# A change to a kernel

A Trainium2 kernel in raw Bass. Each change is traced through the code before it is run; then its result is given, and at the end why.

## The inputs

From the reference program:

~~~python
kernel_name = 'mk_hybrid_d1_jaxref_r8_9e6b59'
~~~

The reference program's inputs, by name, type and shape:

~~~text
L0_attn_a_x: float32 [8, 256, 256]
L0_attn_a_w_qkv: float32 [256, 768]
L0_attn_a_w_out: float32 [256, 256]
L0_attn_a_q_gain: float32 [16]
L0_attn_b_key: float32 [2, 256, 256]
L0_attn_b_value: float32 [2, 256, 256]
L0_attn_b_Wqkv: float32 [768, 256]
L0_attn_b_Wproj: float32 [256, 256]
L0_attn_b_bproj: float32 [256]
L0_ffn_router_w: float32 [256, 64]
L0_ffn_router_bias: float32 [64]
L0_ffn_wg: float32 [64, 256, 64]
L0_ffn_wu: float32 [64, 256, 64]
L0_ffn_wd: float32 [64, 64, 256]
L0_ffn_swg: float32 [2, 256, 256]
L0_ffn_swu: float32 [2, 256, 256]
L0_ffn_swd: float32 [2, 256, 256]
~~~

## The kernel

This version passes the check below. Parts that the changes do not touch are left out, as marked.

~~~python
from contextlib import ExitStack
import numpy as np
import concourse.bass as bass
from concourse import mybir
F32 = mybir.dt.float32
BF16 = mybir.dt.bfloat16
I32 = mybir.dt.int32
U32 = mybir.dt.uint32
ALU = mybir.AluOpType
ACT = mybir.ActivationFunctionType
AX = mybir.AxisListType
P = 128
B, S, D = 8, 256, 256
NT = B * S // P
TB = S // P
GT = 4
GROUPS = NT // GT
KC = D // P
H, HD = 16, 16
VW = 32
E, FF, K = 64, 64, 4
# ... lines 22 to 26 left out
NTILE = B * S * K // P + E
SLOTS = NTILE * P
EPS_LN, EPS_UNIT = 1e-5, 1e-6
GRING = 2 * TB * K
# ... lines 31 to 36 left out
        self.sem, self.per_run = sem, per_run
    def __call__(self, run, count):
        value = count + run * self.per_run
        return self.sem, (max(value, 0) if isinstance(value, int) else value)
def pipeline(eng, items, depth, unroll, step):
    first = 2 * depth
    loops = (items - first) // unroll
    flags = lambda s: [0 <= s - d < items for d in range(depth + 1)]
    for s in range(first):
        step(s, s % unroll, flags(s))
    with eng.Fori(0, loops) as i:
        for j in range(unroll):
# ... lines 49 to 54 stand in the diff
            return ctx.enter_context(nc.sbuf_tensor(name, shape, dt))
        def signal(name, per_run=0):
            return Signal(ctx.enter_context(nc.semaphore(name)), per_run)
        X = sb("X", [P, NT, D])
        stats = sb("stats", [P, NT, 6])
        mv = sb("mv", [P, NT, 2])
        ve = sb("ve", [P, NT])
        rstd = sb("rstd", [P, NT])
        bstats = sb("bstats", [P, TB, 6])
# ... lines 64 to 69 stand in the diff
        ident = sb("ident", [P, P])
        cb = sb("cb", [P, 5 * P], BF16)
        identb, mask_s, mask_t, ltri, onesb = (cb[:, i * P:(i + 1) * P] for i in range(5))
        hot = sb("hot", [P, H])
        mparts = sb("mparts", [P, 2, TB, 24], BF16)
        negmax = sb("negmax", [P, 2, S], BF16)
        rotm = sb("rotm", [P, P])
        headsum = sb("headsum", [P, 32])
        headsel = sb("headsel", [P, 2 * KC, P])
        cs = sb("cs", [P, 2, S])
        gain = sb("gain", [P, KC])
        wqk = [sb(f"wqk{r}", [P, KC, 2 * D]) for r in range(2)]
        wv = [sb(f"wv{r}", [P, KC, D]) for r in range(2)]
        wo = [sb(f"wo{r}", [P, KC, D]) for r in range(2)]
        bproj = sb("bproj", [P, D])
# ... lines 85 to 91 left out
        swd = sb("swd", [P, SC, D])
        oh = sb("oh", [P, NT, K, E], BF16)
        rank = sb("rank", [P, NT, E])
        comb = sb("comb", [P, NT, K])
        slot = sb("slot", [P, NT, K], I32)
        te = sb("te", [1, P // 2], I32)
        eidx = sb("eidx", [P, NT, K])
        big = sb("big", [P, 2 * NT * D])
        v_all = big[:, 0:NT * D].rearrange("p (i h d) -> p i h d", i=NT, h=H)
        xn_all = big[:, 0:NT * D].rearrange("p (i d) -> p i d", i=NT)
        xnt_all = big[:, NT * D:].rearrange("p (c n) -> p c n", c=KC)
        y_all = big[:, NT * D:].rearrange("p (i d) -> p i d", i=NT)
# ... lines 104 to 113 left out
        gring = [big[:, NT * D + D * i:NT * D + D * (i + 1)] for i in range(GRING)]
        tmp = sb("tmp", [P, 8800])
        qr = [tmp[:, 0:1024], tmp[:, 1024:2048]]
# ... lines 117 to 119 left out
        qf = [tmp[:, 3584:4608], tmp[:, 4608:5632]]
        res = tmp[:, 5632:6656]
        rt = tmp[:, 6656:7168]
        pt = [arena[:, 8192 + 1536 * i:9728 + 1536 * i].bitcast(BF16).rearrange("p (s n) -> p s n", s=3) for i in range(2)]
# ... lines 124 to 167 left out
        zero = sb("zero", [P, D])
# ... lines 169 to 175 left out
        xn_ready, xT_done, xt_ready = signal("xn_ready", 16), signal("xT_done", 8), signal("xt_ready", 8)
# ... lines 177 to 181 left out
        p1_ready, res_ready, p2_ready, p3_ready = (signal(n, 8) for n in ("p1_ready", "res_ready", "p2_ready", "p3_ready"))
# ... lines 183 to 189 left out
        hot_in, hot_ready = signal("hot_in"), signal("hot_ready", 3)
# ... lines 191 to 200 left out
        slot_ready, tef_ready, teT_done, te_ready = signal("slot_ready", 4), signal("tef_ready", 1), signal("teT_done", 1), signal("te_ready", 1)
        zeroed, scattered = signal("zeroed"), signal("scattered", 16 * NT * K)
        gu_done, sth_ready, sga_ready, sg_ready = signal("gu_done", 16), signal("sth_ready", 16), signal("sga_ready", 16), signal("sg_ready", 16)
        sd_done, sx_added = signal("sd_done", 8), signal("sx_added", 8)
        fixed_in = [signal(f"fixed_in{i}", 80 * FIXED // FRING) for i in range(FRING // GROUP)]
        over_in = [signal(f"over_in{i}", 64 * FIXED // RING) for i in range(RING)]
        xd_in = [signal(f"xd_in{i}", 16 * PAIRS // XRING) for i in range(XRING)]
        y_out = [signal(f"y_out{i}", 16 * PAIRS // YRING) for i in range(YRING)]
        eT_done, ext_ready, egu_done, eth_ready = (signal(n, PAIRS) for n in ("eT_done", "ext_ready", "egu_done", "eth_ready"))
        eg_ready, eh_ready, ed_done, ya_ready, yv_ready = (signal(n, PAIRS) for n in ("eg_ready", "eh_ready", "ed_done", "ya_ready", "yv_ready"))
        y_zeroed = signal("y_zeroed")
# ... lines 212 to 218 stand in the diff
                  (rb[:, :], "rb"), (iot[:, :], "iot"), (jcol[:, :], "jcol"), (swg[:, :, :], "swg"),
                  (swu[:, :, :], "swu"), (swd[:, :, :], "swd")]
        for r in range(2):
            CONSTS += [(wqk[r][:, :, :], f"wqk{r}"), (wv[r][:, :, :], f"wv{r}"), (wo[r][:, :, :], f"wo{r}")]
        x_tiles = t["x"].rearrange("b (t p) d -> p (b t) d", p=P)
        out_tiles = t["out"].rearrange("b (t p) d -> p (b t) d", p=P)
        parts = t["parts"]
        xd, yd = t["xd"], t["yd"]
        epsu = sb("epsu", [P, 1])[:, :]
        bias_added, stat_a = signal("bias_added"), signal("stat_a", 2 * B)
        yT1_done, yt1_ready, op1_done, x1_added = (signal(n) for n in ("yT1_done", "yt1_ready", "op1_done", "x1_added"))
# ... lines 230 to 260 left out
        def _(sp):
            for q in range(4):
                sp.dma_start(X[:, q * NT // 4:(q + 1) * NT // 4, :], x_tiles[:, q * NT // 4:(q + 1) * NT // 4, :]).then_inc(x_in[q].sem, 16)
# ... lines 264 to 266 left out
            def clear_tiles(b):
                n = NTILE // B
                sp.dma_start(xd.rearrange("(p a) d -> p a d", a=NTILE)[:, bass.ds(b * n, n), :],
                             zero[:, :].rearrange("p (a d) -> p a d", a=1).broadcast_to([P, n, D])).then_inc(zeroed.sem, 16)
            for part in range(3):
                for half in range(2):
                    sp.dma_start(hot[KR + 8 * part:KR + 8 * part + 8, 8 * half:8 * half + 8], t["ident"][0:8, 0:8]).then_inc(hot_in.sem, 16)
            sp.wait_ge(setup_done.sem, 2)
            for r in range(2):
                def store_parts(b):
                    sp.wait_ge(*p3_ready(r, b + 1))
                    dst = parts[b].rearrange("s q n -> (s q) n").rearrange("(d k h) n -> h d k n", d=HD, h=8)
                    for h8 in range(8):
                        sp.dma_start(dst[h8], pt[b % 2][HD * h8:HD * h8 + HD].rearrange("p s (c n) -> p (s c) n", c=4)
                                     ).then_inc(parts_stored[b % 2].sem, 16)
                def load_stack(b):
                    for side, dst in ((0, qs[b % 3]), (1, ks[b % 3])):
                        for n, term in enumerate(TERMS):
                            src = parts[b].rearrange("s q n -> (s q) n").rearrange("(d k h) n -> k d h n", d=HD, h=H)[term[side] * 2 + side]
                            sp.dma_start(dst[HD * n:HD * n + HD, :, :], src).then_inc(stack_in[b % 3].sem, 16)
# ... lines 287 to 305 left out
                def load_over(m):
                    i = m % RING
                    pv = sp.value_load(te[0:1, over_pair(m):over_pair(m) + 1], min_val=0, max_val=EMPTY)
                    for half, ev in enumerate((pv & (E - 1), (pv >> 7) & (E - 1))):
                        w = t["we"][bass.ds(ev, 1)].rearrange("e p n -> (e p) n")
# ... lines 311 to 318 left out
                if r == 0:
                    for b in range(B):
                        n = NTILE // B
                        sp.dma_start(yd.rearrange("(p a) d -> p a d", a=NTILE)[64:, b * n:b * n + n, :],
                                     zero[64:, :].rearrange("p (a d) -> p a d", a=1).broadcast_to([64, n, D])).then_inc(y_zeroed.sem, 16)
# ... lines 324 to 329 left out
            for i in range(0, NT, TB):
                sp.wait_ge(*g_used(1, (i + TB) * K))
                sp.dma_start(out_tiles[:, i:i + TB, :], X[:, i:i + TB, :]).then_inc(stored.sem, 16)
            sp.wait_ge(stored.sem, 16 * NT // TB)
        @block.gpsimd
        def _(pool):
            pool.memset(mhalf[:, :], -0.5).then_inc(vpad.sem, 1)
            pool.wait_ge(vpad.sem, 1)
            def rsqrt_variance(run, n):
                pool.wait_ge(*ve_ready(run, n))
                for tiles in (slice(0, TB), slice(TB, NT)):
                    pool.tensor_tensor(rstd[:, tiles], ve[:, tiles], mhalf[:, tiles], ALU.pow).then_inc(rstd_ready.sem, 1)
            for r in range(2):
                if r == 0:
                    rsqrt_variance(r, 1)
                    pool.wait_ge(cload_in.sem, 16)
                    pool.tensor_copy(cb[:, :], cload).then_inc(cast_done.sem, 1)
                def mark_heads(i):
                    pool.tensor_copy(ks[i][KR:KM, :, :], hot[KR:KM, :].rearrange("p (h o) -> p h o", o=1).broadcast_to([KM - KR, H, S])
                                     ).then_inc(hot_ready.sem, 1)
# ... lines 350 to 357 stand in the diff
                pool.wait_ge(*v_out(r, 8))
                pool.wait_ge(*p3_ready(r, B))
                for i in range(3):
                    pool.memset(vb[i][:, :, :, HD:HD + 1], 1.0)
                    pool.memset(vb[i][:, :, :, HD + 1:VW], 0.0).then_inc(vpad.sem, 1)
                pool.wait_ge(vpad.sem, 1 + 3 * (r + 1))
                def copy_v(b):
                    if b >= 2:
                        pool.wait_ge(*neg_spread(r, b * 2 - 2))
                    if b >= 3:
                        pool.wait_ge(*pv_done(r, (b - 2) * 4))
                    pool.tensor_copy(vb[b % 3][:, :, :, 0:HD], v_all[:, b * TB:(b + 1) * TB, :, :]).then_inc(vb_ready.sem, 1)
                def spread_maxima(b, q):
                    pool.wait_ge(*neg_out(r, b * 2 + q + 1))
                    pool.wait_ge(*vb_ready(r, min(b + 2, B)))
                    pool.tensor_copy(qs[b % 3][KR:KM, 8 * q:8 * q + 8, :],
                                     negmax[KR:KM, q:q + 1, :].broadcast_to([KM - KR, 8, S])).then_inc(neg_spread.sem, 1)
# ... lines 375 to 389 left out
                for i in range(NT):
                    if i == 0 or i == TB:
                        pool.wait_ge(*rstd_ready(r, 2 * (2 - r) - 1 + (i > 0)))
                    pool.tensor_scalar(xn_all[:, i, :], X[:, i, :], mv[:, i, 0:1], rstd[:, i:i + 1],
                                       ALU.subtract, ALU.mult).then_inc(rn_ready.sem, 1)
                pool.wait_ge(zeroed.sem, 16 * B)
                pool.wait_ge(*rn_ready(r, NT))
                for i in range(NT):
                    if i % 4 == 0:
                        pool.wait_ge(*slot_ready(r, i // 4 + 1))
                    for k in range(K):
                        pool.indirect_dma_start(xd[:, :], bass.IndirectOffsetOnAxis(ap=slot[:, i, k:k + 1], axis=0),
# ... lines 402 to 415 left out
                pool.wait_ge(*scattered(r, 16 * NT * K))
                pool.wait_ge(y_zeroed.sem, 16 * B)
                for s in range(XRING):
                    load_rows(s)
                for s in range(PAIRS):
                    if s + XRING < PAIRS:
                        pool.wait_ge(*eT_done(r, s + 1))
                        load_rows(s + XRING)
                    if s >= 3 and s % 2 == 0:
                        store_over(s - 3)
                store_over(PAIRS - 3)
# ... lines 427 to 435 stand in the diff
                        if n >= GRING:
                            pool.wait_ge(*g_used(r, n - GRING + 1))
# ... lines 438 to 447 stand in the diff
            for r in range(2):
                barrier(pe, "pe")
                def project_step(s, i, has):
                    if has[0]:
                        pe.wait_ge(*xn_ready(r, s * 2 + 2))
                        pe.wait_ge(*xt_ready(r, s))
                        for tt in range(TB):
                            for c in range(KC):
                                mm = pe.transpose(ps[0][:, c * S + tt * P:c * S + tt * P + P],
                                                  xn[:, tt, c * P:(c + 1) * P], ident[:, :])
                        mm.then_inc(xT_done.sem, 1)
                    if has[1] and r == 0:
# ... lines 460 to 465 left out
                    if has[0]:
                        pe.wait_ge(*xt_ready(r, s + 1))
                        for side in range(2):
                            pe.wait_ge(*qk_raw(r, s * 2))
                            for j in range(2):
                                col = side * D + j * P
# ... lines 472 to 475 left out
                    if has[1] and r == 0:
# ... lines 477 to 482 left out
                    if has[0]:
                        pe.wait_ge(*v_out(r, s))
                        for tt in range(TB):
                            for c in range(KC):
                                mm = pe.matmul(ps[3][:, tt * D:(tt + 1) * D], xt[:, c, tt * P:(tt + 1) * P],
                                               wv[r][:, c, :], start=(c == 0), stop=(c == KC - 1))
                        mm.then_inc(v_done.sem, 1)
                    if has[1] and r == 0:
                        pe.wait_ge(qn_ready.sem, s * 3)
                        pe.wait_ge(rope_ready.sem, (s - 1) * 2)
                        for side in range(2):
# ... lines 494 to 500 stand in the diff
                    pe.wait_ge(later_in.sem, 16 * (len(CONSTS) - len(FIRST) - 1))
                def scores(b, h):
                    i, n = b % 3, b * H + h
                    if h == 0:
                        pe.wait_ge(*stack_in[i](r, 16 * len(TERMS) * 2 * (b // 3 + 1)))
                    pe.wait_ge(*mx_ready(r, n - 2))
                    bank = score_bank(n)
                    for tt in range(TB):
                        keys = (tt + 1) * P if causal(r) else S
                        at = tt * P if causal(r) else tt * S
# ... lines 511 to 551 left out
                def turn_output(b):
                    pe.wait_ge(*y_ready(r, b * 4 + 4))
                    for tt in range(TB):
                        for c in range(KC):
                            mm = pe.transpose(ps[6][:, c * S + tt * P:c * S + tt * P + P],
                                              yrow[:, tt * D + c * P:tt * D + (c + 1) * P], ident[:, :])
                    mm.then_inc(yT_done.sem, 1)
                def output(b):
                    pe.wait_ge(yt_ready.sem, b + 1)
                    pe.wait_ge(*neg_out(r, min(2 * b + 4, 2 * B)))
                    for tt in range(TB):
                        for c in range(KC):
                            mm = pe.matmul(ps[7][:, tt * D:(tt + 1) * D], yt[:, c * S + tt * P:c * S + tt * P + P],
# ... lines 565 to 597 left out
                if r == 1:
# ... lines 599 to 605 left out
                    def project_tile(b):
                        pe.wait_ge(yt1_ready.sem, b + 1)
                        pe.wait_ge(x1_added.sem, max(b - 1, 0))
                        for tt in range(TB):
                            for c in range(KC):
                                mm = pe.matmul(ps[6 + b % 2][:, tt * D:(tt + 1) * D], ytb[b % 2][:, c * S + tt * P:c * S + tt * P + P],
# ... lines 612 to 665 left out
                def shared_step(s, i, has):
                    for half in range(2):
                        if has[0]:
                            pe.wait_ge(*sg_ready(r, s * 2 + half if half == 0 else s * 2))
                            for w, bank in ((swg, ps[half]), (swu, ps[2 + half])):
                                for j in range(2):
                                    ch = half * 2 + j
                                    for c in range(KC):
                                        mm = pe.matmul(bank[:, j * S:(j + 1) * S], w[:, c, ch * P:(ch + 1) * P],
                                                       xnt_all[:, c, bass.ds(s * S, S)], start=(c == 0), stop=(c == KC - 1))
# ... lines 676 to 679 left out
                    if has[1]:
                        pe.wait_ge(*sg_ready(r, s * 2))
                        pe.wait_ge(*sx_added(r, s - 1))
                        for tt in range(TB):
                            for ch in range(SC):
                                mm = pe.matmul(ps[4][:, tt * D:(tt + 1) * D], sg[1 - i][:, ch, tt * P:(tt + 1) * P],
                                               swd[:, ch, :], start=(ch == 0), stop=(ch == SC - 1))
                        mm.then_inc(sd_done.sem, 1)
                pipeline(pe, B, 1, 2, shared_step)
# ... lines 689 to 697 left out
                def gate_up(j):
# ... lines 699 to 707 left out
                    for part in range(2):
                        for c in range(KC):
                            for tt in range(2):
                                mm = pe.matmul(ps[2 + j % 2][FF * tt:FF * tt + FF, part * P:(part + 1) * P],
                                               w[:, tt, c * 2 * FF + part * FF:c * 2 * FF + part * FF + FF],
                                               xdt[j % 4][:, c, tt * P:(tt + 1) * P], start=(c == 0), stop=(c == KC - 1))
                    mm.then_inc(egu_done.sem, 1)
                def down(j):
# ... lines 716 to 720 left out
                    for tt in range(2):
                        mm = pe.matmul(down_bank(j, tt)[:, 0:D], eh[j % 4][FF * tt:FF * tt + FF, :], w[FF * tt:FF * tt + FF, :],
# ... lines 723 to 733 left out
                        gate_up(s - 1)
        @block.scalar
        def _(act):
            def copy(dst, src):
                return act.activation(dst, src, ACT.Copy)
            act.wait_ge(x_in[3].sem, 16)
            for dst, name in CONSTS:
                if name not in FIRST:
                    act.dma_start(dst, t[name][:, 2048:] if name == "cload" else t[name]).then_inc((cload_in if name == "cload" else later_in).sem, 16)
            act.wait_ge(setup_done.sem, 3)
            for r in range(2):
# ... lines 745 to 750 stand in the diff
                        copy(xt[:, :, :].rearrange("p c n -> p (c n)"), ps[0][:, :]).then_inc(xt_ready.sem, 1)
                    if has[1] and r == 0:
                        act.wait_ge(rinv_ready.sem, s - 1)
                        act.wait_ge(ss_done.sem, s)
                        act.activation(nrm, ps[4][:, 0:S], ACT.Sqrt, bias=epsu).then_inc(nrm_ready.sem, 1)
                    if has[last]:
                        n = s - last
                        k = i if r == 0 else 1 - i
# ... lines 759 to 766 stand in the diff
                                act.wait_ge(qn_ready.sem, before(s, 3))
                            elif side == 0:
                                act.wait_ge(*res_ready(r, before(s, 1)))
                            act.wait_ge(*qk_done(r, s * 2 + side + 1))
                            act.activation(qr[i][:, side * 512:(side + 1) * 512], ps[1 + side][:, :], ACT.Copy,
                                           scale=HD ** -0.5 if r == 1 and side == 0 else 1.0).then_inc(qk_raw.sem, 1)
                        if has[last] and side == 0 and r == 0:
                            second_part(n, k)
                    if has[0]:
                        act.wait_ge(*qk_raw(r, s * 2 + 2))
                        if r == 0:
                            act.wait_ge(ss_done.sem, s)
                            act.activation(sq, qr[i], ACT.Square).then_inc(sq_ready.sem, 1)
                        else:
                            first_part(s, i, qr[i])
                        act.wait_ge(*v_done(r, s + 1))
                        copy(v_all[:, bass.ds(s * TB, TB), :, :].rearrange("p t h d -> p (t h d)"), ps[3][:, :]).then_inc(v_out.sem, 1)
                def first_part(n, k, src):
                    act.wait_ge(*parts_stored[k](r, (n - (k if not isinstance(n, int) else n % 2)) * 64))
                    copy(pt[k][:, 0, :], src).then_inc(p1_ready.sem, 1)
                def second_part(n, k):
                    act.wait_ge(*res_ready(r, n + 1))
# ... lines 789 to 795 stand in the diff
                    act.wait_ge(op_done.sem, b)
                    copy(yt, ps[6][:, :]).then_inc(yt_ready.sem, 1)
                def take_maxima(b, q):
                    act.wait_ge(*mT_done(r, b * 2 + q + 1))
                    act.wait_ge(*neg_spread(r, b * 2 + q - 1))
                    copy(negmax[KR:KM, q, :], ps[7][KR:KM, 0:S]).then_inc(neg_out.sem, 1)
                def take_group(b, g):
                    act.wait_ge(*pv_done(r, b * 4 + g + 1))
                    act.wait_ge(*oT_done(r, b * 4 + g - 1))
                    copy(ot[g % 2], ps[4][:, g % 2 * S:g % 2 * S + S]).then_inc(ot_ready.sem, 1)
# ... lines 806 to 849 left out
                def shared_step(s, i, has):
                    if has[0]:
# ... lines 852 to 856 left out
                pipeline(act, B, 1, 2, shared_step)
# ... lines 858 to 862 left out
                def first_results(j):
                    act.wait_ge(*ed_done(r, j + 1))
                    act.wait_ge(*y_out[j % YRING](r, 16 * (j // YRING)))
                    copy(ypair[j % YRING][:, 0, :], down_bank(j, 0)[:, 0:D]).then_inc(ya_ready.sem, 1)
# ... lines 867 to 890 left out
        def _(dve):
# ... lines 892 to 894 left out
            for i in range(NT):
                if i % (NT // 4) == 0:
                    dve.wait_ge(x_in[i // (NT // 4)].sem, 16)
                dve.bn_stats(stats[:, i, :], X[:, i, :]).then_inc(stat_b.sem, 1)
# ... lines 899 to 906 left out
            def make_rstd(r, n):
                dve.tensor_scalar(ve[:, :], mv[:, :, 1], EPS_LN, None, ALU.add).then_inc(ve_ready.sem, 1)
            def wait_rstd(r, n, b):
                if isinstance(b, int) and b < 2:
                    dve.wait_ge(*rstd_ready(r, 2 * n - 1 + b))
            def normalise(b, done):
                for tt in range(TB):
                    at = bass.ds(b * TB + tt, 1)
                    dve.tensor_scalar(xn[:, tt, :], X[:, at, :].rearrange("p a d -> p (a d)"),
                                      mv[:, at, 0:1].rearrange("p a o -> p (a o)"), rstd[:, at],
                                      ALU.subtract, ALU.mult).then_inc(done.sem, 1)
            def combine(run, b, i):
                for m in range(TB * K):
                    k, tt = m // TB, m % TB
                    dve.wait_ge(*g_in[i * TB * K + m](run, 16 * (b // 2 + 1) if isinstance(b, int) else (b - i + 2) * 8))
                    if k:
                        dve.wait_ge(*g_used(run, b * TB * K + (m - 1)))
                        settle()
                    at = bass.ds(b * TB + tt, 1)
                    xr = X[:, at, :].rearrange("p a d -> p (a d)")
                    dve.scalar_tensor_tensor(out=xr, in0=gring[i * TB * K + m], scalar=comb[:, at, k:k + 1].rearrange("p a o -> p (a o)"),
                                             in1=xr, op0=ALU.mult, op1=ALU.add).then_inc(g_used.sem, 1)
            def batch_norm(b):
                dve.wait_ge(*g_used(0, (b + 1) * TB * K))
                settle()
                for tt in range(TB):
                    dve.bn_stats(bstats[:, tt, :], X[:, bass.ds(b * TB + tt, 1), :].rearrange("p a d -> p (a d)")).then_inc(bstat_done.sem, 1)
                dve.wait_ge(bstat_done.sem, (b + 1) * TB)
                settle()
                for tt in range(TB):
# ... lines 937 to 964 stand in the diff
                        rt2 = rt.rearrange("p (a n) -> p a n", a=2)
                        dve.wait_ge(rot_done.sem, s - 1)
                        dve.tensor_tensor(rt2, ps[6][:, :].rearrange("p (a n) -> p a n", a=2), sin, ALU.mult).then_inc(rope_ready.sem, 1)
# ... lines 968 to 992 stand in the diff
                            dve.scalar_tensor_tensor(out=q[:, c * S:(c + 1) * S], in0=raw[:, c * S:(c + 1) * S],
# ... lines 994 to 1000 stand in the diff
                def group(b, g):
                    if g == 0 and r == 0:
                        dve.wait_ge(yT_done.sem, b)
                    dve.wait_ge(*oT_done(r, b * 4 + g + 1))
                    o4 = ps[6][:, 0:2 * P].rearrange("p (t j w) -> p t j w", t=TB, j=4)
                    rs3 = rs.rearrange("p (t j o) -> p t j o", t=TB, o=1)
                    dve.reciprocal(rs3, o4[:, :, :, HD:HD + 1]).then_inc(rs_ready.sem, 1)
                    dve.wait_ge(*rs_ready(r, b * 4 + g + 1))
                    if r == 0:
                        y4 = yrow.rearrange("p (t g j d) -> p t g j d", t=TB, g=4, j=4)[:, :, g, :, :]
# ... lines 1011 to 1013 left out
                    dve.tensor_tensor(y4, o4[:, :, :, 0:HD], rs3.broadcast_to([P, TB, 4, HD]), ALU.mult).then_inc(y_ready.sem, 1)
                def maximum(b, h):
                    bank = score_bank(b * H + h)
                    dve.wait_ge(*s1_done(r, b * H + h + 1))
                    if causal(r):
                        ins = dve.tensor_reduce(mx[:, :, h], bank[:, 0:3 * P].rearrange("p (a n) -> p a n", a=3), AX.X, ALU.max, negate=True)
                    else:
                        ins = dve.tensor_reduce(mx[:, 0:TB, h], bank[:, :].rearrange("p (t n) -> p t n", t=TB), AX.X, ALU.max, negate=True)
                    ins.then_inc(mx_ready.sem, 1)
                def split_maxima(b, q):
# ... lines 1024 to 1035 left out
                    dve.tensor_tensor(left, m, hi, ALU.subtract).then_inc(rem_ready.sem, 1)
# ... lines 1037 to 1039 left out
                    dve.tensor_tensor(lo, left, mid, ALU.subtract).then_inc(lo_ready.sem, 1)
                def add_out(s, added, out):
                    b = s - 1
                    xb = X[:, bass.ds(b * TB, TB), :]
                    dve.tensor_tensor(xb, xb, out[:, :].rearrange("p (t d) -> p t d", t=TB), ALU.add).then_inc(added.sem, 1)
                    dve.wait_ge(added.sem, s)
                    settle()
                    for tt in range(TB):
                        dve.bn_stats(stats[:, bass.ds(b * TB + tt, 1), :].rearrange("p a o -> p (a o)"),
                                     X[:, bass.ds(b * TB + tt, 1), :].rearrange("p a d -> p (a d)")).then_inc(stat_a.sem, 1)
# ... lines 1050 to 1065 left out
                if r == 1:
                    dve.wait_ge(bias_added.sem, B)
                    for b in range(B + 1):
                        if b < B:
                            dve.wait_ge(op1_done.sem, b + 1)
                            xb = X[:, b * TB:b * TB + TB, :]
                            dve.tensor_tensor(xb, xb, ps[6 + b % 2][:, :].rearrange("p (t d) -> p t d", t=TB), ALU.add).then_inc(x1_added.sem, 1)
                        if b >= 1:
                            dve.wait_ge(x1_added.sem, b)
                            for i in range((b - 1) * TB, b * TB):
                                dve.bn_stats(stats[:, i, :], X[:, i, :]).then_inc(stat_a.sem, 1)
# ... lines 1077 to 1088 left out
                for g in range(GROUPS):
# ... lines 1090 to 1094 left out
                    dve.tensor_tensor(lb.rearrange("p (t e) -> p t e", t=GT), lg,
                                      rb[:, :].rearrange("p (a e) -> p a e", a=1).broadcast_to([P, GT, E]), ALU.add).then_inc(topk.sem, 1)
                    dve.wait_ge(*ex_ready(r, g - 1))
                    dve.tensor_reduce(nmx[g % 2], lg, AX.X, ALU.max, negate=True).then_inc(nmx_ready.sem, 1)
# ... lines 1099 to 1105 left out
                    picked = i8.rearrange("p (t k) -> p t k", t=GT)[:, :, 0:K]
# ... lines 1107 to 1109 left out
                    dve.tensor_tensor(ohg.rearrange("p t k e -> p (t k) e"),
                                      iotb[:, :].rearrange("p (a e) -> p a e", a=1).broadcast_to([P, GT * K, E]),
                                      idxb.rearrange("p (a o) -> p a o", o=1).broadcast_to([P, GT * K, E]),
# ... lines 1113 to 1115 left out
                    dve.tensor_tensor(pairk, oh2[:, :, 0:2 * E], oh2[:, :, 2 * E:4 * E], ALU.add).then_inc(pairk_ready.sem, 1)
                    dve.wait_ge(*pairk_ready(r, g + 1))
                    dve.wait_ge(*rank_done(r, g - 1))
                    dve.tensor_tensor(m, pairk[:, :, 0:E], pairk[:, :, E:2 * E], ALU.add).then_inc(msk_ready.sem, 1)
                    dve.wait_ge(*msk_ready(r, g + 1))
                    dve.sem_inc(lg_read.sem, 1)
                    dve.tensor_tensor(msum, msk[g % 2][:, 0:2 * E], msk[g % 2][:, 2 * E:4 * E], ALU.add).then_inc(msum_ready.sem, 1)
                    dve.wait_ge(*msum_ready(r, g + 1))
                    dve.tensor_tensor(cumh, cum[g % 2], msum[:, 0:E], ALU.add).then_inc(cum_half.sem, 1)
                    dve.wait_ge(*cum_half(r, g + 1))
                    dve.wait_ge(*rank_done(r, g))
                    dve.tensor_tensor(cum[(g + 1) % 2], cumh, msum[:, E:2 * E], ALU.add).then_inc(cum_ready.sem, 1)
# ... lines 1128 to 1133 left out
                link(dve.tensor_scalar(cnt_i, ps[4][:, 0:E], float(P - 1), None, ALU.add))
                link(dve.tensor_single_scalar(cnt_i, cnt_i, 7, ALU.arith_shift_right))
                link(dve.tensor_copy(ntf, cnt_i))
                link(dve.tensor_scalar(ntf, ntf, -1.0, 0.0, ALU.add, ALU.max))
                link(dve.tensor_tensor_scan(incl, one64, ntf, 0.0, ALU.mult, ALU.add))
                link(dve.tensor_tensor(base, incl, ntf, ALU.subtract))
                link(dve.tensor_scalar(base, base, float(B * S), None, ALU.mult))
                link(dve.tensor_scalar(home, eidx[:, :, :].rearrange("p i k -> p (i k)"), float(P), None, ALU.mult))
                dve.wait_ge(*rank_out(r, GROUPS))
                sm = slotmap.rearrange("p (i e) -> p i e", i=NT)
                link(dve.tensor_tensor(sm, rank[:, :, :], base.rearrange("p (a e) -> p a e", a=1).broadcast_to([P, NT, E]), ALU.add))
                for q in range(4):
                    for i in range(4):
                        ii = 4 * q + i
                        ins = dve.tensor_tensor(prod[:, i * 256:(i + 1) * 256].rearrange("p (k e) -> p k e", k=K), oh[:, ii, :, :],
                                                sm[:, ii:ii + 1, :].broadcast_to([P, K, E]), ALU.mult)
                    link(ins)
                    link(dve.tensor_reduce(slotf, prod.rearrange("p (a e) -> p a e", e=E), AX.X, ALU.add))
# ... lines 1152 to 1158 left out
                    link(dve.tensor_scalar(ov_f, ov_f, float(P), float((E - 1) * P), ALU.mult, ALU.add))
                    link(dve.tensor_tensor(ov_f, ov_f, start, ALU.subtract))
                    dve.tensor_tensor(rk_f, rk_f, start, ALU.add)
                    link(dve.tensor_tensor(ov_f, ov_f, far, ALU.mult))
                    dve.tensor_tensor(slot[:, 4 * q:4 * q + 4, :].rearrange("p i k -> p (i k)"), ov_f, rk_f, ALU.add).then_inc(slot_ready.sem, 1)
                    dve.wait_ge(*slot_ready(r, q + 1))
                link(dve.tensor_scalar(cmp, incl, jcol[:, 0:1], None, ALU.is_le))
                dve.tensor_reduce(tef, cmp, AX.X, ALU.add).then_inc(tef_ready.sem, 1)
# ... lines 1167 to 1169 left out
                link(dve.scalar_tensor_tensor(out=two[:, :, 0], in0=two[:, :, 1], scalar=128.0, in1=two[:, :, 0], op0=ALU.mult, op1=ALU.add))
                dve.tensor_copy(te[:, :], two[:, :, 0]).then_inc(te_ready.sem, 1)
                disp_base[0] += d[0]
                def gates(b):
                    c0 = b * 4 + r * (4 * B)
                    ohb = oh[:, bass.ds(b * TB, TB), :, :].rearrange("p t k e -> p (t k) e")
                    pr = prod[:, 0:TB * K * E]
                    for tt in range(TB):
                        ins = dve.tensor_tensor(pr[:, tt * K * E:(tt + 1) * K * E].rearrange("p (k e) -> p k e", k=K), ohb[:, tt * K:(tt + 1) * K, :],
                                                ex[:, bass.ds(b * TB + tt, 1), :].broadcast_to([P, K, E]), ALU.mult)
                    ins.then_inc(gate.sem, 1)
                    dve.wait_ge(gate.sem, c0 + 1)
                    dve.tensor_reduce(gk, pr.rearrange("p (a e) -> p a e", e=E), AX.X, ALU.add).then_inc(gate.sem, 1)
                    dve.wait_ge(gate.sem, c0 + 2)
                    dve.tensor_reduce(gs, gk.rearrange("p (t k) -> p t k", t=TB), AX.X, ALU.add).then_inc(gate.sem, 1)
                    dve.wait_ge(gate.sem, c0 + 3)
                    dve.reciprocal(gr, gs).then_inc(gate.sem, 1)
                    dve.wait_ge(gate.sem, c0 + 4)
                    dve.tensor_tensor(comb[:, bass.ds(b * TB, TB), :], gk.rearrange("p (t k) -> p t k", t=TB),
                                      gr.rearrange("p (t o) -> p t o", o=1).broadcast_to([P, TB, K]), ALU.mult)
                def shared_step(s, i, has):
                    if has[0]:
                        for half in range(2):
                            lo, hi = half * 512, (half + 1) * 512
                            dve.wait_ge(*sth_ready(r, s * 2 + half + 1))
                            dve.scalar_tensor_tensor(out=sth[:, lo:hi], in0=sth[:, lo:hi], scalar=1.0, in1=ps[half][:, :],
                                                     op0=ALU.add, op1=ALU.mult).then_inc(sga_ready.sem, 1)
# ... lines 1197 to 1199 left out
                            dve.scalar_tensor_tensor(out=sg[i][:, 2 * half:2 * half + 2, :].rearrange("p c n -> p (c n)"),
                                                     in0=sth[:, lo:hi], scalar=0.5, in1=ps[2 + half][:, :],
                                                     op0=ALU.mult, op1=ALU.mult).then_inc(sg_ready.sem, 1)
                    if has[0]:
                        gates(s)
                    if has[1]:
                        dve.wait_ge(*sd_done(r, s))
                        xb = X[:, bass.ds((s - 1) * TB, TB), :]
                        dve.tensor_tensor(xb, xb, ps[4][:, :].rearrange("p (t d) -> p t d", t=TB), ALU.add).then_inc(sx_added.sem, 1)
                pipeline(dve, B, 1, 2, shared_step)
                barrier(dve, "dve")
                def gated(j):
                    bank = ps[2 + j % 2]
                    dve.wait_ge(*eth_ready(r, j + 1))
                    dve.scalar_tensor_tensor(out=eg[j % 2], in0=eth[j % 2], scalar=1.0, in1=bank[:, 0:P],
                                             op0=ALU.add, op1=ALU.mult).then_inc(eg_ready.sem, 1)
                    dve.wait_ge(*eg_ready(r, j + 1))
                    dve.wait_ge(*ed_done(r, j - 3))
                    dve.scalar_tensor_tensor(out=eh[j % 4], in0=eg[j % 2], scalar=0.5, in1=bank[:, P:2 * P],
                                             op0=ALU.mult, op1=ALU.mult).then_inc(eh_ready.sem, 1)
                def second_results(j):
                    dve.wait_ge(*ed_done(r, j + 1))
                    dve.wait_ge(*y_out[j % YRING](r, 16 * (j // YRING)))
                    dve.tensor_copy(ypair[j % YRING][:, 1, :], down_bank(j, 1)[:, 0:D]).then_inc(yv_ready.sem, 1)
# ... lines 1224 to 1230 left out
                if r == 1:
                    for b in range(B):
                        combine(r, b, b % 2)
                dve.drain()
EVEN_FIRST = list(range(0, H, 2)) + list(range(1, H, 2))
def constants():
# ... lines 1237 to 1239 left out
    for part in range(3):
        for h in range(H):
            sel[32 * part + h, h, :] = 1.0
# ... lines 1243 to 1262 left out
def layout(v):
    g = {k: np.asarray(a) for k, a in v.items()}
    a = dict(constants())
    a["x"] = g["L0_attn_a_x"]
    w = g["L0_attn_a_w_qkv"].reshape(D, 3, H, HD)[:, :, EVEN_FIRST, :].reshape(D, 3 * D)
    a["wqk0"], a["wv0"] = chunked(w[:, :2 * D]), chunked(w[:, 2 * D:])
    a["wo0"] = chunked(g["L0_attn_a_w_out"].reshape(H, HD, D)[EVEN_FIRST].reshape(D, D))
    a["gain"] = np.repeat(g["L0_attn_a_q_gain"][EVEN_FIRST], HD).reshape(KC, P).T
    w = g["L0_attn_b_Wqkv"].reshape(H, 3, HD, D).transpose(3, 1, 0, 2).reshape(D, 3 * D)
    a["wqk1"], a["wv1"] = chunked(w[:, :2 * D]), chunked(w[:, 2 * D:])
    a["wo1"] = chunked(g["L0_attn_b_Wproj"].T)
    a["bproj"] = np.tile(g["L0_attn_b_bproj"], (P, 1))
    a["rw"], a["rb"] = chunked(g["L0_ffn_router_w"]), np.tile(g["L0_ffn_router_bias"], (P, 1))
    a["swg"] = chunked(g["L0_ffn_swg"].transpose(1, 0, 2).reshape(D, SH))
    a["swu"] = chunked(g["L0_ffn_swu"].transpose(1, 0, 2).reshape(D, SH))
    a["swd"] = chunked(g["L0_ffn_swd"].reshape(SH, D))
# ... lines 1279 to 1281 left out
    return {k: np.ascontiguousarray(x) for k, x in a.items()}
def kernel(**inputs):
# ... lines 1284 to 1286 left out
    arrays = {f"in_{k}": a for k, a in layout(inputs).items()}
    t = {k[3:]: nc.dram_tensor(k, a.shape, F32, kind="ExternalInput").ap() for k, a in arrays.items()}
    t["out"] = nc.dram_tensor("out", (B, S, D), F32, kind="ExternalOutput").ap()
    t["parts"] = nc.dram_tensor("parts", (B, 3, 2 * D, S), BF16, kind="Internal").ap()
    t["xd"] = nc.dram_tensor("xd", (SLOTS, D), F32, kind="Internal").ap()
    t["yd"] = nc.dram_tensor("yd", (SLOTS, D), F32, kind="Internal").ap()
# ... lines 1293 to 1295 left out
~~~

## The check

Each version is built for the chip and then run in the instruction-level simulator with its race detector on. The run must end, and the outputs must be finite and agree with the reference within bounds. A version can fail by a data race, a semaphore race, a deadlock, NaN or inf, wrong values, a read of memory that it has not written, or a refusal by the build. The simulator fills memory that was never written with NaN and refuses most reads of bytes that still belong to an earlier tile. The race detector takes semaphore waits and drains, with what follows from them, as order. Queue order serves between TensorE's matmuls and transposes, except in the row-tile case below; on another engine it does not order a compute instruction's write after an earlier compute instruction's read, whatever the distance. It also counts as data races, when nothing orders them, two engines on one PSUM bank and 32-partition quadrant, reads included; two matmuls from different row tiles of one tiling mode into one bank and quadrant; and two Pool instructions in which different Q7 cores both read or both write the same 16 partitions, the cores being counted from each operand's start partition. A wait on an engine's compute instruction covers its earlier compute instructions. Most reads of SBUF or PSUM bytes last written under another tensor's name are refused, padding included.

## Change 1, to the kernel above

~~~diff
--- before.py
+++ after.py
@@ -49,6 +49,9 @@
             step(i * unroll + (first + j), (first + j) % unroll, [True] * (depth + 1))
     for s in range(first + loops * unroll, items + depth):
         step(s, s % unroll, flags(s))
+def straight(items, depth, unroll, step):
+    for s in range(items + depth):
+        step(s, s % unroll, [0 <= s - d < items for d in range(depth + 1)])
 def build(nc, t):
     with ExitStack() as ctx:
         def sb(name, shape, dt=F32):
@@ -64,6 +67,7 @@
         bmv = sb("bmv", [P, TB, 2])
         bve = sb("bve", [P, TB])
         brstd = sb("brstd", [P, TB])
+        bsd = sb("bsd", [P, TB])
         mhalf = sb("mhalf", [P, NT])
         xn = sb("xn", [P, TB, D])
         xt = sb("xt", [P, KC, S])
@@ -212,7 +216,7 @@
         g_in = [signal(f"g_in{i}", 16 * NT * K // GRING) for i in range(GRING)]
         g_used = signal("g_used", NT * K)
         bstat_done, baggr_done = signal("bstat_done"), signal("baggr_done")
-        bve_ready, brstd_ready, stored = signal("bve_ready"), signal("brstd_ready"), signal("stored")
+        bve_ready, bsd_ready, brstd_ready, stored = signal("bve_ready"), signal("bsd_ready"), signal("brstd_ready"), signal("stored")
         FIRST = ("ident", "rotm", "headsum", "headsel", "cs", "gain", "wqk0", "wv0")
         CONSTS = [(cload, "cload"), (ident[:, :], "ident"), (rotm[:, :], "rotm"), (headsum[:, :], "headsum"), (headsel[:, :, :], "headsel"),
                   (cs[:, :, :], "cs"), (gain[:, :], "gain"), (bproj[:, :], "bproj"), (rw[:, :, :], "rw"),
@@ -350,8 +354,6 @@
                 if r == 0:
                     pool.wait_ge(cast_done.sem, 1)
                     pool.wait_ge(hot_in.sem, 16 * 6)
-                else:
-                    pool.wait_ge(brstd_ready.sem, B)
                 mark_heads(0)
                 mark_heads(1)
                 pool.wait_ge(*hot_ready(r, 2))
@@ -427,9 +429,6 @@
                 store_over(PAIRS - 1)
                 for i in range(YRING):
                     pool.wait_ge(*y_out[i](r, 16 * PAIRS // YRING))
-                def batch_rstd(b):
-                    pool.wait_ge(bve_ready.sem, b + 1)
-                    pool.tensor_tensor(brstd[:, :], bve[:, :], mhalf[:, 0:TB], ALU.pow).then_inc(brstd_ready.sem, 1)
                 for b in range(B):
                     for m in range(TB * K):
                         n = b * TB * K + m
@@ -438,10 +437,6 @@
                         pool.indirect_dma_start(gring[n % GRING], None, yd[:, :],
                                                 bass.IndirectOffsetOnAxis(ap=slot[:, b * TB + m % TB, m // TB:m // TB + 1], axis=0)
                                                 ).then_inc(g_in[n % GRING].sem, 16)
-                    if r == 0 and b:
-                        batch_rstd(b - 1)
-                if r == 0:
-                    batch_rstd(B - 1)
         @block.tensor
         def _(pe):
             pe.wait_ge(consts_in.sem, 16 * len(FIRST))
@@ -494,7 +489,10 @@
                             mm = pe.matmul(ps[6][:, side * S:(side + 1) * S], rotm[:, :],
                                            qf[1 - i][:, side * 512:side * 512 + S], start=True, stop=True)
                         mm.then_inc(rot_done.sem, 1)
-                pipeline(pe, B, 2 - r, 2, project_step)
+                if r == 0:
+                    pipeline(pe, B, 2, 2, project_step)
+                else:
+                    straight(B, 1, 2, project_step)
                 barrier(pe, "pe")
                 if r == 0:
                     pe.wait_ge(cast_done.sem, 1)
@@ -745,6 +743,11 @@
                 barrier(act, "act")
                 def project_step(s, i, has):
                     last = 2 - r
+                    if has[0] and r == 1:
+                        act.wait_ge(bve_ready.sem, s + 1)
+                        act.activation(bsd[:, :], bve[:, :], ACT.Sqrt).then_inc(bsd_ready.sem, 1)
+                    if has[last] and r == 1:
+                        second_part(s - 1, 1 - i)
                     if has[0]:
                         act.wait_ge(*xT_done(r, s + 1))
                         act.wait_ge(*v_done(r, s))
@@ -759,8 +762,6 @@
                     if has[last] and r == 0:
                         act.wait_ge(qf_ready.sem, n + 1)
                         first_part(n, k, qf[k])
-                    if has[last] and r == 1:
-                        second_part(n, k)
                     for side in range(2):
                         if has[0]:
                             if side == 0 and r == 0:
@@ -789,7 +790,10 @@
                     copy(pt[k][:, 1, :], res).then_inc(p2_ready.sem, 1)
                 def before(n, per):
                     return max((n - 1) * per, 0) if isinstance(n, int) else (n - 1) * per
-                pipeline(act, B, 2 - r, 2, project_step)
+                if r == 0:
+                    pipeline(act, B, 2, 2, project_step)
+                else:
+                    straight(B, 1, 2, project_step)
                 barrier(act, "act")
                 def take_turned(b):
                     act.wait_ge(yT_done.sem, b + 1)
@@ -937,28 +941,40 @@
                     dve.bn_aggr(bmv[:, tt, :], bstats[:, tt, :]).then_inc(baggr_done.sem, 1)
                 dve.wait_ge(baggr_done.sem, (b + 1) * TB)
                 settle()
+                dve.wait_ge(bsd_ready.sem, b)
                 dve.tensor_scalar(bve[:, :], bmv[:, :, 1], EPS_LN, None, ALU.add).then_inc(bve_ready.sem, 1)
+            def batch_normalise(b):
+                dve.wait_ge(*xT_done(1, b))
+                dve.wait_ge(bsd_ready.sem, b + 1)
+                dve.reciprocal(brstd[:, :], bsd[:, :]).then_inc(brstd_ready.sem, 1)
                 dve.wait_ge(brstd_ready.sem, b + 1)
                 settle()
                 for tt in range(TB):
-                    dve.tensor_scalar(xn[:, tt, :], X[:, bass.ds(b * TB + tt, 1), :].rearrange("p a d -> p (a d)"),
-                                      bmv[:, tt, 0:1], brstd[:, tt:tt + 1], ALU.subtract, ALU.mult).then_inc(xn_ready.sem, 1)
+                    dve.tensor_scalar(xn[:, tt, :], X[:, b * TB + tt, :], bmv[:, tt, 0:1], brstd[:, tt:tt + 1],
+                                      ALU.subtract, ALU.mult).then_inc(xn_ready.sem, 1)
+            def split_rest(b):
+                dve.wait_ge(*p1_ready(1, b + 1))
+                dve.wait_ge(*p2_ready(1, b))
+                dve.wait_ge(*p3_ready(1, b))
+                dve.tensor_tensor(res, qr[b % 2], pt[b % 2][:, 0, :], ALU.subtract).then_inc(res_ready.sem, 1)
+            def split_last(b):
+                dve.wait_ge(*p2_ready(1, b + 1))
+                dve.tensor_tensor(pt[b % 2][:, 2, :], res, pt[b % 2][:, 1, :], ALU.subtract).then_inc(p3_ready.sem, 1)
+            def add_bias(b):
+                xb = X[:, b * TB:b * TB + TB, :]
+                dve.wait_ge(*xn_ready(1, (b + 1) * TB))
+                dve.tensor_tensor(xb, xb, bproj[:, :].rearrange("p (a d) -> p a d", a=1).broadcast_to([P, TB, D]),
+                                  ALU.add).then_inc(bias_added.sem, 1)
             for r in range(2):
                 barrier(dve, "dve")
                 if r == 0:
                     make_rstd(r, 1)
                 def project_step(s, i, has):
-                    last = 2 - r
-                    if has[0] and r == 1:
-                        combine(0, s, i)
                     if has[0]:
                         dve.wait_ge(*xT_done(r, s))
-                        if r == 0:
-                            wait_rstd(r, 1, s)
-                            normalise(s, xn_ready)
-                        else:
-                            batch_norm(s)
-                    if r == 0 and has[2]:
+                        wait_rstd(r, 1, s)
+                        normalise(s, xn_ready)
+                    if has[2]:
                         roped = qf[i].rearrange("p (a n) -> p a n", a=2)[:, :, 0:S]
                         cos = cs[:, 0:1, :].broadcast_to([P, 2, S])
                         sin = cs[:, 1:2, :].broadcast_to([P, 2, S])
@@ -968,25 +984,20 @@
                         dve.tensor_tensor(roped, roped, cos, ALU.mult).then_inc(rope_ready.sem, 1)
                         dve.wait_ge(rope_ready.sem, (s - 1) * 2)
                         dve.tensor_tensor(roped, roped, rt2, ALU.add).then_inc(qf_ready.sem, 1)
-                    if has[1] and r == 0:
+                    if has[1]:
                         dve.wait_ge(nrm_ready.sem, s)
                         dve.wait_ge(spread_done.sem, s - 1)
                         dve.reciprocal(rinv, nrm).then_inc(rinv_ready.sem, 1)
-                    if has[last]:
-                        n = s - last
-                        src, part = (qf[i], pt[i]) if r == 0 else (qr[1 - i], pt[1 - i])
+                    if has[2]:
+                        n = s - 2
+                        src, part = qf[i], pt[i]
                         dve.wait_ge(*p1_ready(r, n + 1))
                         dve.wait_ge(*p2_ready(r, n))
                         dve.wait_ge(*p3_ready(r, n))
                         dve.tensor_tensor(res, src, part[:, 0, :], ALU.subtract).then_inc(res_ready.sem, 1)
-                        if r == 1:
-                            xb = X[:, bass.ds((s - 1) * TB, TB), :]
-                            dve.wait_ge(*xn_ready(r, s * 2))
-                            dve.tensor_tensor(xb, xb, bproj[:, :].rearrange("p (a d) -> p a d", a=1).broadcast_to([P, TB, D]),
-                                              ALU.add).then_inc(bias_added.sem, 1)
                         dve.wait_ge(*p2_ready(r, n + 1))
                         dve.tensor_tensor(part[:, 2, :], res, part[:, 1, :], ALU.subtract).then_inc(p3_ready.sem, 1)
-                    if has[1] and r == 0:
+                    if has[1]:
                         raw, q = qr[1 - i], qf[1 - i]
                         dve.wait_ge(spread_done.sem, s)
                         for c in range(KC):
@@ -994,7 +1005,20 @@
                                                      scalar=gain[:, c:c + 1], in1=ps[5][:, c * S:(c + 1) * S],
                                                      op0=ALU.mult, op1=ALU.mult).then_inc(qn_ready.sem, 1)
                         dve.tensor_tensor(q[:, 512:1024], raw[:, 512:1024], ps[7][:, :], ALU.mult).then_inc(qn_ready.sem, 1)
-                pipeline(dve, B, 2 - r, 2, project_step)
+                if r == 0:
+                    pipeline(dve, B, 2, 2, project_step)
+                else:
+                    for b in range(B + 1):
+                        if b < B:
+                            combine(0, b, b % 2)
+                            batch_norm(b)
+                        if b >= 1:
+                            split_rest(b - 1)
+                        if b < B:
+                            batch_normalise(b)
+                            add_bias(b)
+                        if b >= 1:
+                            split_last(b - 1)
                 barrier(dve, "dve")
                 if r == 0:
                     dve.wait_ge(later_in.sem, 16 * (len(CONSTS) - len(FIRST) - 1))
~~~

### Trace

1. The diff, hunk by hunk.
   - `straight` is added, an unrolled form of `pipeline`.
   - SBUF `bsd` [P, TB] fp32 and semaphore `bsd_ready` (per_run 0) are added.
   - Pool loses the run 1 wait `brstd_ready >= B` before `mark_heads`, and loses `batch_rstd`.
   - PE run 1 projection goes through `straight`.
   - ACT run 1 gains a Sqrt from `bve` to `bsd`, and `second_part` moves to the start of the step.
   - ACT run 1 goes through `straight`.
   - DVE `batch_norm` ends at `bve`. New helpers are `batch_normalise`, `split_rest`, `split_last` and `add_bias`, touching `brstd`, `xn`, `res`, `pt`, `X`.
   - DVE `project_step` becomes run 0 only, and run 1 gets a Python loop over b = 0..8.

2. `straight(B, 1, 2, ...)` gives s = 0..8, i = s % 2, with has = [s<8, 1<=s<=8]. The old pipeline had first = 2, loops = 3 and a tail of s = 8, so the trips and flags are the same. In run 1 `last` is 1 on ACT, so `has[1]` exists. DVE's `has[2]` is now reached only with depth 2. Integer s takes the integer branches: `first_part` waits `(n - n % 2) * 64`, so n = 2 and n = 3 both give 128, one store of 8 DMAs times 16 on that parity. n = 7 gives 384, three stores. `combine` with an integer waits 16*(b//2+1): 16 for b = 0, 1 and 64 for b = 6, 7, which equals `g_in`'s per_run of 64.

3. Can DVE and ACT deadlock? Trip 0: DVE combines, sets `bve_ready` = 1 and waits `bsd_ready >= 1`. ACT step 0 waits `bve_ready >= 1`, issues Sqrt, then waits `xT_done(1,1)` = 9. DVE goes on through the reciprocal and `xn_ready` 18. PE transposes, ACT copies `xt`, PE projects, and ACT reaches `p1_ready(1,1)` = 9. Trip 1: DVE runs combine and `batch_norm(1)`, waits `bsd_ready >= 1` and sets `bve_ready` = 2. `split_rest(0)` waits `p1_ready` 9 and gives `res_ready` 9. ACT step 1 runs Sqrt and then `second_part(0)`, which needs exactly `res_ready` 9. No circular wait forms.

4. Middle trip b = 4: `split_rest(3)` needs `p1_ready(1,4)` from ACT step 3, `p2_ready(1,3)` from `second_part(2)` at step 3, and `p3_ready(1,3)` from `split_last(2)` in DVE trip 3. All precede it. Last trip b = 8: ACT step 8 skips Sqrt and waits `res_ready(1,8)`. DVE issues `split_rest(7)` and then waits `p2_ready(1,8)`. Both end with 8 increments, as does `bias_added`.

5. Single buffers between the engines. ACT reads `bve`; DVE's next write waits `bsd_ready >= b`, which covers the read. ACT overwrites `bsd` at step s after `bve_ready >= s+1`. That increment is issued after the reciprocal of s-1, and a wait on an engine's compute instruction covers its earlier compute instructions. The two Sqrt writes are ordered through the same wait, since DVE waited for the earlier one. First read of `bsd` follows `bsd_ready >= 1`, so no unwritten byte is read.

6. DVE to itself. Does `reciprocal` overwrite `brstd` while an old normalise reads it? `add_bias(b)` waits `xn_ready(1,(b+1)*TB)`: 18 for b = 0 and 32 for b = 7, so both reads are finished. `bmv` now lives across `split_rest`, but the next `bn_aggr` comes later than that same wait. `brstd` is read after `brstd_ready >= b+1` plus `settle()`. The Trainium skill's VectorE page warns that DVE's pipeline flush does not make a same-engine read-after-write safe; the semaphore wait here meets that.

7. `xn`: `dve.wait_ge(*xT_done(1, b))` stands before the writes, so PE has read the previous pair. b = 0 waits 8, the total of run 0. `add_bias` writes X rows after the normalise that read them, and `combine`'s additions were waited through `g_used` in `batch_norm`. `bproj` arrived under `later_in`, waited by DVE in run 0.

8. `res`, `qr`, `pt`. `split_rest(b)` writes `res` after `p2_ready(1,b)` (ACT's read) and `p3_ready(1,b)` (DVE's own read). ACT overwrites `qr[i]` at step s only after `res_ready(1, s-1)`, the completion of `split_rest(s-2)`, the reader of the same parity. `second_part(s-1, 1-i)` hits the parity that `first_part(s-1)` filled, and that slot's store was waited there. `split_last` reads after `p2_ready(1,b+1)`.

9. Pool without the wait. The removed wait ordered Pool's `brstd` write from partition 0 before `mark_heads` from partition KR, a different core assignment. That write is gone. The preceding Pool compute instructions, the `xn_all` tensor_scalars, were covered by `rn_ready(r, NT)`; indirect DMAs with their waits follow.

10. Does `mark_heads` now hit memory of an earlier phase? It is reached after the gather n = 63, which waited `g_used(0,48)`. Any such increment comes from `combine` in run 1, after `barrier(dve, "dve")`; its body is left out, but PE and ACT take it too, so their expert work in run 0 lies before. Against the current projection buffers: in run 0 the same two marks also run beside projection with `pt`, `qr` and `v_all` live. One thing differs in run 1: `gring` fills `big[:, NT*D:]`, and the old wait also implied all 64 gathers were used. The placement of `ks` is in left-out lines. A deferred third mark, with `pt` at arena words 8192 to 11264, fits `ks` inside the arena, but this is not printed.

11. Gather ring: slot n is refilled after `g_used(r, n-GRING+1)`, so n = 16 waits 1 and n = 63 waits 48. Each such count is reached in a DVE trip that needs only earlier gathers. Pool no longer stops for `bve_ready`, which only frees it.

12. Operands: Sqrt reads [P, 2] fp32 in SBUF with default bias, as the Square call does. The input is variance plus 1e-5, positive. The skill's ScalarE page recommends VectorE's reciprocal beside Sqrt and measures a Sqrt error of 58 ULP, well below what the later normalisation feels. `bsd` is 8 bytes of data per partition, and one more semaphore is used; neither total can be formed. No new PSUM access is added on DVE.

13. Weighing: the handshakes `bve_ready`/`bsd_ready`, `p1`/`res`/`p2`/`p3` and `xn_ready` close on every trip. The riskiest new access is the earlier `mark_heads` write in run 1. It is closed against the expert phase by `pool.wait_ge(*g_used(r, n - GRING + 1))` behind the barrier, and left slightly open only by the unseen placement of `ks` relative to `gring`. The forecast is a pass, with a data race as the remaining alternative.

Verdict before the run: it passes the check (chance of passing: 80 in 100).

### Result

The version failed with a data race.

~~~text
RaceCondition: Serialization hazard (Pool instruction with Q7 core 6 reading SBUF partitions 96-111 then Pool instruction with Q7 core 0 reading SBUF partitions 96-111): the earlier instruction completes at semaphore $219 >= 64 and engine Pool has only waited for $219 >= 48 when the current instruction issues; two Q7 cores both reading, or both writing, the same 16 SBUF partitions at the same time can corrupt data and hang the Pool engine (seen on trn2 hardware). Make the Pool engine wait for the earlier instruction's completion before it issues the current one.
Earlier instruction:
I-6396 :  PL DMACopy out=[dt.float32@big_set+4096:[[8192, 128], [1, 256]]] in=[dt.float32@yd_set:[[256, 16384], [1, 256]], dt.int32@slot_set+48:[[64, 128], [1, 1]], R[Pool_last_index_6394]] queue=qPoolDynamic mode=Copy oob_is_err=True cce_op=AluOpType.bypass single_packet=False ant_dge_precooked=False  update:S[g_in0]+=16
Current instruction:
I-6457 :  PL TensorCopy out=[dt.bfloat16@arena_set+2363392:[[24576, 24], [1, 4096]]] in=[dt.float32@hot_set+1536:[[16, 24], [1, 16], [0, 256]]]  update:S[hot_ready]++1
~~~

## Trying a fix

The message pairs a gather of run 0 with a run 1 `mark_heads` copy. `slot_set+48` is i = 12, k = 0, so b = 6, m = 0 and n = 48, the fourth gather on `g_in0`, complete at $219 >= 64. The last ring wait, at n = 63, is `g_used(0, 48)`; it covers gathers 0 to 47, hence only 48. The copy reads `hot` from partition 96, which counts as core 0 there, while core 6 serves the gather's partitions 96-111. Deleting `pool.wait_ge(brstd_ready.sem, B)` set this off: it had also implied every gather's use, and step 9 dropped it. All sixteen gathers n = 48 to 63 are exposed. Pool needs their completion before the first mark; `g_used(0, NT * K)` gives it with one wait, and keeps the write behind the ring's last use.

~~~diff
--- before.py
+++ after.py
@@ -355,4 +355,6 @@
                     pool.wait_ge(cast_done.sem, 1)
                     pool.wait_ge(hot_in.sem, 16 * 6)
+                else:
+                    pool.wait_ge(*g_used(0, NT * K))
                 mark_heads(0)
                 mark_heads(1)
~~~

DVE raises `g_used` to 64 only after `combine` has waited for every `g_in` slot at 64, so Pool then knows all gathers complete. No deadlock is expected: trip 7 of DVE needs gathers already issued, and the printed projection handshakes need no Pool work. The next `g_used` increments depend on run 1 gathers, which follow this wait. The remaining risk is a fault in the new DVE and ACT handshakes that the first message hid; the printed lines show none. Chance of passing: 88 in 100.

The patched version passed the check.

The run confirms that `g_used(0, NT * K)` in run 1 removes the hazard and uncovers no second fault; the patched version was not run on a chip. The patch cures the fault by adding real order. It waits for the gathered rows' use as well as their arrival, so it gives up the overlap of the first two marks with the last combines, and keeps the rest of the change. The paragraph before the patch blames the deleted `brstd_ready` wait alone. The deleted `batch_rstd(B - 1)` had already made Pool wait for `bve_ready` 8, which gives the same order, so the order was lost only because both waits went.

## Why change 1 failed

The rule comes from the check and the message: two Pool instructions may not both read, or both write, the same 16 partitions from different Q7 cores unless a wait or a drain, or what follows from them, orders the later one after the earlier one. Before the change, `batch_rstd(B - 1)` gave that order through `bve_ready` 8, set only after all of `combine(0, 7)`. The hazard is real on trn2; the skill's GPSIMD page also says that consecutive Pool instructions are no barrier between cores.

The trace in hindsight. Step 9 went wrong. It noted that `mark_heads` uses a different core assignment, but tested that only against the removed `brstd` write and the `xn_all` instructions, and passed over the nearest neighbours with "indirect DMAs with their waits follow". Those waits were never counted for core order.

Step 10 had both numbers, `g_used(0,48)` and "the old wait also implied all 64 gathers were used", yet asked only about memory overlap. Step 11 was wrong to say that dropping Pool's stops for `bve_ready` "only frees it": the stops for `bve_ready` 7 and 8 were what proved the last sixteen gathers finished. Step 13 then put the remaining doubt on the placement of `ks`, which is irrelevant to a pair of reads of `slot` and `hot`. The patched version passed with that placement unchanged.

The value of KR is not printed before the run, but `load_stack` fills rows `HD * n` upward from 0, likely all beneath the `[KR:KM]` rows. The copy would then start above the first 16 partitions, while the offset reads start at partition 0, so the different cores could be expected before the run.

To carry over. When a change removes a wait on Pool, list every earlier Pool instruction it proved finished, indirect DMAs and their offset reads included, and compare Q7 cores by start partition with every later Pool instruction that no remaining wait orders after it, wherever both read or both write the same 16 partitions, even in different tensors.
